# A change to a kernel

A Trainium2 kernel in Tile. Each change is traced through the code before it is run; then its result is given, and at the end why.

## The inputs

From the reference program:

~~~python
kernel_name = 'mk_sandwich_d2_jaxref_r8_67a172'
~~~

The reference program's inputs, by name, type and shape:

~~~text
L0_attn_x: float32 [16, 256, 128]
L0_attn_wq: float32 [128, 128]
L0_attn_wkv: float32 [256, 128]
L0_attn_wo: float32 [128, 128]
L0_attn_gamma: float32 [128]
L0_attn_beta: float32 [128]
L0_ffn_in_proj_w: float32 [384, 128]
L0_ffn_in_proj_b: float32 [384]
L0_ffn_out_w: float32 [128, 128]
L0_ffn_out_b: float32 [128]
L0_ffn_ln1_g: float32 [128]
L0_ffn_ln1_b: float32 [128]
L0_ffn_router_w: float32 [8, 128]
L0_ffn_router_b: float32 [8]
L0_ffn_w1: float32 [8, 128, 128]
L0_ffn_b1: float32 [8, 128]
L0_ffn_w2: float32 [8, 128, 128]
L0_ffn_b2: float32 [8, 128]
L0_ffn_ln2_g: float32 [128]
L0_ffn_ln2_b: float32 [128]
L1_attn_ln_g: float32 [128]
L1_attn_ln_b: float32 [128]
L1_attn_W_in: float32 [128, 256]
L1_attn_conv_w: float32 [128, 1, 4]
L1_attn_conv_b: float32 [128]
L1_attn_dt_w: float32 [128, 128]
L1_attn_dt_b: float32 [128]
L1_attn_B_w: float32 [128, 16]
L1_attn_C_w: float32 [128, 16]
L1_attn_log_A: float32 [128]
L1_attn_D_param: float32 [128]
L1_attn_W_out: float32 [128, 128]
L1_ffn_w1_w: float32 [512, 128]
L1_ffn_w1_s: float32 [512]
L1_ffn_w2_w: float32 [512, 128]
L1_ffn_w2_s: float32 [512]
L1_ffn_h1_w: float32 [512, 512]
L1_ffn_h1_s: float32 [512]
L1_ffn_h2_w: float32 [512, 512]
L1_ffn_h2_s: float32 [512]
L1_ffn_w3_w: float32 [128, 512]
L1_ffn_w3_s: float32 [128]
~~~

## The kernel

This version passes the check below. Parts that the changes do not touch are left out, as marked.

~~~python
import math
from contextlib import ExitStack
import concourse.bass as bass
import concourse.tile as tile
from concourse import mybir
from concourse.masks import make_identity
from concourse._compat import with_exitstack
F32 = mybir.dt.float32
F32R = mybir.dt.float32r
I32 = mybir.dt.int32
AF = mybir.ActivationFunctionType
ALU = mybir.AluOpType
AX = mybir.AxisListType
PSUM = bass.MemoryType.PSUM
P = 128
NS = 16
NH = 16
HD = 8
WIN = 16
NE = 8
DS = 16
KC = 4
G = 4
NG = NS // G
GN = G * P
EPS = 1e-5
def bc(ap, dims):
    return bass.AP(ap.tensor, ap.offset, [list(ap.ap[0])] + [list(d) for d in dims])
@with_exitstack
def sandwich_kernel(ctx: ExitStack, tc: tile.TileContext, I: dict, out: bass.AP):
    nc = tc.nc
# ... lines 32 to 46 stand in the diff
            nc.sync.dma_start(
                out=X[:, c, g * G : (g + 1) * G, :],
                in_=x[g * G : (g + 1) * G, c * P : (c + 1) * P, :].rearrange("n t d -> t n d"),
# ... lines 50 to 58 stand in the diff
        return t
    def load_row(name):
        n = I[name].shape[0]
# ... lines 62 to 115 stand in the diff
        for i in range(G):
            V.bn_stats(st[:, i, :], src[:, i, :])
        for i in range(G):
# ... lines 119 to 125 stand in the diff
            for i in range(G):
                S.activation(dst[:, i, :], src[:, i, :], AF.Identity, bias=nm[:, i : i + 1], scale=rs[:, i : i + 1])
        else:
            for i in range(G):
                V.tensor_scalar(
                    dst[:, i, :], src[:, i, :], mv[:, i, 0:1], rs[:, i : i + 1], ALU.subtract, ALU.mult
                )
    def affine(t, g_row, b_row):
        PL.tensor_tensor(t, t, row(g_row), ALU.mult)
        PL.tensor_tensor(t, t, row(b_row), ALU.add)
    def transposed(src):
        ps = mm_tile()
        for i in range(G):
# ... lines 139 to 145 stand in the diff
        xs = X[:, c, g * G : (g + 1) * G, :]
        norm(y, y if src is None else src, on_act=True)
# ... lines 148 to 157 stand in the diff
            n0 = g * G
            xn = g_tile("xn")
            norm(xn, X[:, c, n0 : n0 + G, :])
            ps = transposed(xn)
            xT = g_tile("xT")
            S.copy(flat(xT), ps)
            q = a2.tile([P, G, P], F32, tag="q", name="q")
            kp = a2.tile([P, G, WIN + P], F32, tag="kp", name="kp")
            vp = a2.tile([P, G, WIN + P], F32, tag="vp", name="vp")
            ps = mm_tile()
            PE.matmul(ps, lhsT=wqT, rhs=flat(xT), start=True, stop=True)
            S.copy(flat(q), ps)
            for w, t, tail in ((wkT, kp, k_tail), (wvT, vp, v_tail)):
                ps = mm_tile()
                PE.matmul(ps, lhsT=w, rhs=flat(xT), start=True, stop=True)
                S.copy(t[:, :, WIN:], ps.rearrange("p (g t) -> p g t", t=P))
                if c == 0:
                    PL.memset(t[:, :, 0:WIN], 0.0)
                    PL.tensor_copy(tail[:, n0 : n0 + G, :], t[:, :, P : P + WIN])
                else:
                    PL.tensor_copy(t[:, :, 0:WIN], tail[:, n0 : n0 + G, :])
            msgT = a2.tile([P, G, P], F32, tag="msgT", name="msgT")
            for j in range(G):
                pr = big.tile([P, WIN, P], F32, tag="pa", name="pr")
                PL.tensor_tensor(
                    pr, bc(q[:, j, :], [[0, WIN], [1, P]]), bc(kp[:, j, :], [[1, WIN], [1, P]]), ALU.mult
                )
# ... lines 185 to 191 stand in the diff
                    S.activation(
                        tf[:, 2 * r * GN : 2 * (r + 1) * GN],
                        ps.rearrange("p a b -> p (a b)"),
                        AF.Sigmoid,
                        scale=qk_scale,
                    )
                V.tensor_tensor(tau, tau, bc(vp[:, j, :], [[1, WIN], [1, P]]), ALU.mult)
                V.tensor_reduce(msgT[:, j, :], tau.rearrange("p w t -> p t w"), AX.X, ALU.add)
            ps = mm_tile()
            for j in range(G):
                PE.matmul(ps[:, j * P : (j + 1) * P], lhsT=msgT[:, j, :], rhs=woT, start=True, stop=True)
            y = g_tile("y")
            V.tensor_tensor(flat(y), ps, flat(xn), ALU.add)
            norm(y, y)
            affine(y, gamma, beta)
            residual(c, g, y)
        def cross_attention_and_experts(c):
            xn2 = a1.tile([P, NS, P], F32, tag="xn2", name="xn2")
            qkv = a1.tile([P, NS, 3 * P], F32, tag="qkv", name="qkv")
            for g in range(NG):
                xg = xn2[:, g * G : (g + 1) * G, :]
                norm(xg, X[:, c, g * G : (g + 1) * G, :])
                ps = transposed(xg)
                xT = g_tile("xT")
                S.copy(flat(xT), ps)
                for i in range(G):
                    ps = mm_tile()
                    PE.matmul(ps[:, : 3 * P], lhsT=xT[:, i, :], rhs=inT, start=True, stop=True)
                    V.tensor_tensor(qkv[:, g * G + i, :], ps[:, : 3 * P], in_b, ALU.add)
            for g in range(NG):
                ctx_t = attend(g, qkv)
                moe(c, g, xn2[:, g * G : (g + 1) * G, :], ctx_t)
        def attend(g, qkv):
            sc = a2.tile([P, G, NS, NH], F32, tag="sc", name="sc")
            for i in range(G):
                pr = big.tile([P, NS, P], F32, tag="pa", name="pr2")
                PL.tensor_tensor(pr, bc(qkv[:, g * G + i, 0:P], [[0, NS], [1, P]]), qkv[:, :, P : 2 * P], ALU.mult)
                V.tensor_reduce(
                    sc[:, i, :, :], pr.rearrange("p s (h d) -> p s h d", d=HD), AX.X, ALU.add
                )
            mx = small.tile([P, G, NH], F32, tag="mx", name="mx")
            over_s = sc.rearrange("p i s h -> p i h s")
            V.tensor_reduce(mx, over_s, AX.X, ALU.max)
            spread = bc(mx, [[NH, G], [0, NS], [1, NH]])
            V.tensor_tensor(sc, sc, spread, ALU.subtract)
            scf = sc.rearrange("p i s h -> p (i s h)")
            S.activation(scf, scf, AF.Exp, scale=qk_scale)
            sm = small.tile([P, G, NH], F32, tag="sm", name="sm")
            V.tensor_reduce(sm, over_s, AX.X, ALU.add)
            V.reciprocal(sm, sm)
            ct = a1.tile([P, G, P], F32, tag="ctx", name="ct")
            for i in range(G):
                pv = big.tile([P, NS, P], F32, tag="pb", name="pv")
                V.tensor_tensor(
                    pv.rearrange("p s (h d) -> p s h d", d=HD),
                    bc(sc[:, i, :, :], [[NH, NS], [1, NH], [0, HD]]),
                    qkv[:, :, 2 * P :].rearrange("p s (h d) -> p s h d", d=HD),
                    ALU.mult,
                )
                V.tensor_reduce(ct[:, i, :], pv.rearrange("p s c -> p c s"), AX.X, ALU.add)
            ct3 = ct.rearrange("p i (h d) -> p (i h) d", d=HD)
            PL.tensor_tensor(ct3, ct3, bc(sm, [[1, G * NH], [0, HD]]), ALU.mult)
            return ct
        def moe(c, g, xg, ct):
            ps = transposed(ct)
            cT = g_tile("xT")
            S.copy(flat(cT), ps)
            ps = mm_tile()
            for i in range(G):
                PE.matmul(ps[:, i * P : (i + 1) * P], lhsT=cT[:, i, :], rhs=outT, start=True, stop=True)
            h = a2.tile([P, G, P], F32, tag="h", name="h")
            V.tensor_tensor(flat(h), ps, flat(xg), ALU.add)
            PL.tensor_tensor(h, h, row(out_b), ALU.add)
            norm(h, h)
            affine(h, ln1_g, ln1_b)
            ps = transposed(h)
            hT = g_tile("xT")
            S.copy(flat(hT), ps)
            ps = mm_tile()
            for i in range(G):
                PE.matmul(ps[:, i * NE : (i + 1) * NE], lhsT=hT[:, i, :], rhs=routT, start=True, stop=True)
            pb = small.tile([P, G, NE], F32, tag="pb", name="pb")
            V.tensor_tensor(
                pb, ps[:, : G * NE].rearrange("p (i e) -> p i e", e=NE), bc(rout_b, [[0, G], [1, NE]]), ALU.add
            )
            r1 = small.tile([P, G], F32, tag="r1", name="r1")
            V.tensor_reduce(r1, pb, AX.X, ALU.max)
            V.tensor_tensor(pb, pb, bc(r1, [[1, G], [0, NE]]), ALU.subtract)
            S.activation(pb.rearrange("p i e -> p (i e)"), pb.rearrange("p i e -> p (i e)"), AF.Exp)
            r2 = small.tile([P, G], F32, tag="r2", name="r2")
            V.tensor_reduce(r2, pb, AX.X, ALU.add)
            V.reciprocal(r2, r2)
            V.tensor_tensor(pb, pb, bc(r2, [[1, G], [0, NE]]), ALU.mult)
            gt = small.tile([P, G, NE, NE], F32, tag="gt", name="gt")
            eq = small.tile([P, G, NE, NE], F32, tag="eq", name="eq")
            p_j = bc(pb, [[NE, G], [0, NE], [1, NE]])
            p_e = bc(pb, [[NE, G], [1, NE], [0, NE]])
            every = [[0, G], [NE, NE], [1, NE]]
            V.tensor_tensor(gt, p_j, p_e, ALU.is_gt)
            V.tensor_tensor(eq, p_j, p_e, ALU.is_equal)
            V.tensor_tensor(eq, eq, bc(before, every), ALU.mult)
            V.tensor_tensor(gt, gt, eq, ALU.add)
            sel = small.tile([P, G, NE], F32, tag="sel", name="sel")
            V.tensor_reduce(sel, gt, AX.X, ALU.add)
            V.tensor_scalar(sel, sel, 1.5, None, ALU.is_lt)
            V.tensor_tensor(eq, bc(sel, [[NE, G], [0, NE], [1, NE]]), bc(after, every), ALU.mult)
            mask = small.tile([P, G, NE], F32, tag="mask", name="mask")
            V.tensor_reduce(mask, eq, AX.X, ALU.add)
            V.tensor_scalar(mask, mask, 0.5, None, ALU.is_lt)
            V.tensor_tensor(mask, mask, sel, ALU.mult)
            ps = mm_tile()
            PE.transpose(ps[: G * NE, :P], mask.rearrange("p i e -> p (i e)"), ident)
            mT = small.tile([G * NE, P], F32, tag="mT", name="mT")
            V.tensor_copy(mT, ps[: G * NE, :P])
            ps = mm_tile()
            PE.matmul(ps, lhsT=mT, rhs=b2x.rearrange("p i c -> p (i c)"), start=True, stop=True)
            acc = g_tile("y")
            V.tensor_tensor(flat(acc), ps, flat(h), ALU.add)
            for e in range(NE):
                ps = mm_tile()
                PE.matmul(ps, lhsT=w1T[:, e, :], rhs=flat(hT), start=True, stop=True)
                he = a2.tile([P, G, P], F32, tag="he", name="he")
                S.activation(flat(he), ps, AF.Gelu, bias=b1T[:, e : e + 1])
                ps = mm_tile()
                for i in range(G):
                    PE.matmul(ps[:, i * P : (i + 1) * P], lhsT=he[:, i, :], rhs=w2T[:, e, :], start=True, stop=True)
                tm = a2.tile([P, G, P], F32, tag="tm", name="tm")
                V.tensor_tensor(
                    tm, ps.rearrange("p (i c) -> p i c", c=P), bc(mask[:, :, e : e + 1], [[NE, G], [0, P]]), ALU.mult
                )
                PL.tensor_tensor(acc, acc, tm, ALU.add)
            norm(acc, acc)
            affine(acc, ln2_g, ln2_b)
            residual(c, g, acc)
        for c in range(2):
            for g in range(NG):
                window_attention(c, g)
# ... lines 329 to 334 stand in the diff
    twr = {n: tw_pool.tile([P, k, o], F32R, name="r_" + n) for n, (k, o) in TW.items()}
    rest = const.tile([P, len(TW)], F32, name="rest")
    with tc.tile_pool(name="raw", bufs=1) as raw_pool:
        for i, (n, (k, o)) in enumerate(TW.items()):
            raw = raw_pool.tile([P, k, o], F32, name="raw_" + n)
            nc.gpsimd.dma_start(out=raw, in_=tern_src(n))
            r = twr[n].rearrange("p k o -> p (k o)")
            w = raw.rearrange("p k o -> p (k o)")
            V.tensor_copy(r, w)
            V.tensor_tensor(w, w, r.bitcast(F32), ALU.not_equal)
            V.tensor_reduce(rest[:, i : i + 1], w, AX.X, ALU.max)
    V.tensor_reduce(rest[:, 0:1], rest, AX.X, ALU.max)
    ps = ps_mm.tile([P, GN], F32, tag="mm", name="mm")
    PE.transpose(ps[0:1, :P], rest[:, 0:1], ident)
    V.tensor_reduce(rest[0:1, 1:2], ps[0:1, :P], AX.X, ALU.max)
# ... lines 350 to 443 stand in the diff
            norm(xn, X[:, c, n0 : n0 + G, :])
            ps = transposed(xn)
            if exact:
                xh = d1.tile([P, GN], F32R, tag="xh", name="xh")
                xl = d1.tile([P, GN], F32R, tag="xl", name="xl")
                S.copy(xh, ps)
                V.tensor_tensor(xl, ps, xh.bitcast(F32), ALU.subtract)
                parts = [[xh, xl]]
            else:
                xT = g_tile("xT")
                S.copy(flat(xT), ps)
                parts = [[flat(xT)]]
            def product(ps, w, o, parts):
                n = len(parts) * len(parts[0])
                i = 0
                for k, xs in enumerate(parts):
                    for xp in xs:
                        PE.matmul(ps, lhsT=w[:, k, o * P : (o + 1) * P], rhs=xp, start=(i == 0), stop=(i == n - 1))
                        i += 1
            def parts_of(o, f, hi, lo):
                if o % 2:
                    V.tensor_copy(hi[:, o, :], f)
                    PL.tensor_tensor(lo[:, o, :], f, hi[:, o, :].bitcast(F32), ALU.subtract)
                else:
                    S.copy(hi[:, o, :], f)
                    V.tensor_tensor(lo[:, o, :], f, hi[:, o, :].bitcast(F32), ALU.subtract)
            def layer(tag, unit, parts):
                if exact:
                    hi, lo = (d1.tile([P, 4, GN], F32R, tag=tag + t, name=tag + t) for t in "hl")
                    for o in range(4):
                        f = d1.tile([P, GN], F32, tag="f", name="f", bufs=4)
                        unit(o, f, parts)
                        parts_of(o, f, hi, lo)
                    return [[hi[:, k, :], lo[:, k, :]] for k in range(4)]
                f = d1.tile([P, 4, GN], F32, tag=tag + "h", name=tag)
                for o in range(4):
                    unit(o, f[:, o, :], parts)
                return [[f[:, k, :]] for k in range(4)]
            W = weights[exact]
            def gate(o, f, parts):
                pa, pb = mm_tile(), mm_tile()
                product(pa, W["tw1T"], o, parts)
                product(pb, W["tw2T"], o, parts)
                a = d1.tile([P, GN], F32, tag="a", name="a")
                S.activation(a, pa, AF.Silu, scale=s1[:, o : o + 1])
                V.scalar_tensor_tensor(f, pb, s2[:, o : o + 1], a, ALU.mult, ALU.mult)
            def hidden(wn, sc):
                def unit(o, f, parts):
                    ps = mm_tile()
                    product(ps, W[wn], o, parts)
                    S.activation(f, ps, AF.Gelu, scale=sc[:, o : o + 1])
                return unit
            parts = layer("u", gate, parts)
            parts = layer("v", hidden("th1T", sh1), parts)
            parts = layer("u", hidden("th2T", sh2), parts)
            ps = mm_tile()
            product(ps, W["tw3T"], 0, parts)
            yT = g_tile("xT")
            S.activation(flat(yT), ps, AF.Identity, scale=s3)
            ps = transposed(yT)
            y = g_tile("y")
            residual(c, g, y, ps.rearrange("p (j c) -> p j c", c=P))
            nc.sync.dma_start(
                out=out[n0 : n0 + G, c * P : (c + 1) * P, :].rearrange("n t d -> t n d"),
                in_=X[:, c, n0 : n0 + G, :],
            )
        weights = {True: twr}
        with tc.If(with_rest < 1) as is_exact:
            for c in range(2):
                for g in range(NG):
                    ffn(c, g, True)
        with is_exact.Else():
            with tc.tile_pool(name="raw2", bufs=1) as raw_pool:
                weights[False] = {n: load(n, [P, k, o], tern_src(n), nc.gpsimd, raw_pool) for n, (k, o) in TW.items()}
                for c in range(2):
                    for g in range(NG):
                        ffn(c, g, False)
def _arrays(d):
    import numpy as np
    f = lambda name: np.asarray(d[name])
    wkv = f("L0_attn_wkv").reshape(NH, 2, HD, P)
    a, b, s, t = "L0_attn_", "L0_ffn_", "L1_attn_", "L1_ffn_"
    got = {
        "x": f(a + "x"),
        "wqT": f(a + "wq").T,
        "wkT": wkv[:, 0].reshape(P, P).T,
        "wvT": wkv[:, 1].reshape(P, P).T,
        "woT": f(a + "wo").T,
        "gamma": f(a + "gamma"),
        "beta": f(a + "beta"),
        "inT": f(b + "in_proj_w").T,
        "in_b": f(b + "in_proj_b"),
        "outT": f(b + "out_w").T,
        "out_b": f(b + "out_b"),
        "ln1_g": f(b + "ln1_g"),
        "ln1_b": f(b + "ln1_b"),
        "ln2_g": f(b + "ln2_g"),
        "ln2_b": f(b + "ln2_b"),
        "routT": f(b + "router_w").T,
        "rout_b": f(b + "router_b"),
        "w1T": f(b + "w1").transpose(0, 2, 1),
        "w2T": f(b + "w2").transpose(0, 2, 1),
        "b1T": f(b + "b1").T,
        "b2": f(b + "b2"),
        "ln_g": f(s + "ln_g"),
        "ln_b": f(s + "ln_b"),
        "W_in": f(s + "W_in"),
        "conv_w": f(s + "conv_w").reshape(P, KC),
        "conv_b": f(s + "conv_b"),
        "dt_w": f(s + "dt_w"),
        "dt_b": f(s + "dt_b"),
        "B_w": f(s + "B_w"),
        "C_w": f(s + "C_w"),
        "log_A": f(s + "log_A"),
        "D": f(s + "D_param"),
        "W_out": f(s + "W_out"),
# ... lines 560 to 564 left out
        "s1": f(t + "w1_s").reshape(4, P).T,
        "s2": f(t + "w2_s").reshape(4, P).T,
        "sh1": f(t + "h1_s").reshape(4, P).T,
        "sh2": f(t + "h2_s").reshape(4, P).T,
        "s3": f(t + "w3_s"),
    }
    return {k: np.ascontiguousarray(v) for k, v in got.items()}
def kernel(**inputs):
# ... lines 573 to 576 left out
    for name, a in _arrays(inputs).items():
        arrays[f"in_{name}"] = a
        aps[name] = nc.dram_tensor(f"in_{name}", a.shape, mybir.dt.from_np(a.dtype), kind="ExternalInput").ap()
    out = nc.dram_tensor("out_0", (NS, 2 * P, P), F32, kind="ExternalOutput").ap()
# ... lines 581 to 584 left out
~~~

## The check

Each version is built for the chip and then run in the instruction-level simulator with its race detector on. The run must end, and the outputs must be finite and agree with the reference within bounds. A version can fail by a data race, a semaphore race, a deadlock, NaN or inf, wrong values, a read of memory that it has not written, or a refusal by the build. The simulator fills memory that was never written with NaN and refuses most reads of bytes that still belong to an earlier tile. Tile gives a tile its slot at its first write; tiles of one tag take their slots in the order in which the code first writes them, while other ready work may be reordered; a deadlock over slots is found when the kernel is built.

## Change 1, to the kernel above

~~~diff
--- before.py
+++ after.py
@@ -32,15 +32,13 @@
     V, S, PL, PE = nc.vector, nc.scalar, nc.gpsimd, nc.tensor
     x = I["x"]
     const = ctx.enter_context(tc.tile_pool(name="const", bufs=1))
-    grp = ctx.enter_context(tc.tile_pool(name="grp", bufs=3))
+    g_pool, w_pool = [None], [None]
     small = ctx.enter_context(tc.tile_pool(name="small", bufs=4))
-    ps_mm = ctx.enter_context(tc.tile_pool(name="ps_mm", bufs=3, space=PSUM))
-    ps_wide = ctx.enter_context(tc.tile_pool(name="ps_wide", bufs=2, space=PSUM))
-    ps_acc = ctx.enter_context(tc.tile_pool(name="ps_acc", bufs=1, space=PSUM))
+    ps_mm = ctx.enter_context(tc.tile_pool(name="ps_mm", bufs=6, space=PSUM))
     def mm_tile():
         return ps_mm.tile([P, GN], F32, tag="mm", name="mm")
-    def wide_tile():
-        return ps_wide.tile([P, 2, GN], F32, tag="wide", name="wide")
+    def wide_tile(wide_pool):
+        return wide_pool[0].tile([P, 2, GN], F32, tag="wide", name="wide")
     X = const.tile([P, 2, NS, P], F32, name="X")
     for c in range(2):
         for g in range(NG):
@@ -50,9 +48,10 @@
             )
     ident = const.tile([P, P], F32, name="ident")
     make_identity(nc, ident)
-    mhalf = const.tile([P, G], F32, name="mhalf")
+    mhalf = const.tile([P, NS], F32, name="mhalf")
     PL.memset(mhalf, -0.5)
-    def load(name, shape=None, src=None, q=None, pool=const):
+    def load(name, shape=None, src=None, q=None, pool=None):
+        pool = pool or w_pool[0]
         src = I[name] if src is None else src
         t = pool.tile(list(shape or src.shape), F32, name="c_" + name)
         (q or nc.scalar).dma_start(out=t, in_=src)
@@ -62,54 +61,19 @@
         return load(name, [P, n], I[name].partition_broadcast(P))
     def load_col(name):
         return load(name, [P, 1], I[name].rearrange("(p o) -> p o", o=1))
-    wqT, wkT, wvT, woT = (load(n) for n in ("wqT", "wkT", "wvT", "woT"))
-    gamma, beta = load_row("gamma"), load_row("beta")
-    heads = const.tile([P, P], F32, name="heads")
-    PL.memset(heads, 1.0)
-    h3 = heads.rearrange("p (h d) -> p h d", d=HD)
-    PL.affine_select(
-        out=h3, in_=h3, compare_op=ALU.is_ge, fill=0.0, base=0, pattern=[[-HD, NH], [0, HD]], channel_multiplier=1
-    )
-    PL.affine_select(
-        out=h3, in_=h3, compare_op=ALU.is_ge, fill=0.0, base=HD - 1, pattern=[[HD, NH], [0, HD]], channel_multiplier=-1
-    )
-    inT = load("inT")
-    in_b = load_row("in_b")
-    outT = load("outT")
-    out_b = load_row("out_b")
-    ln1_g, ln1_b, ln2_g, ln2_b = (load_row(n) for n in ("ln1_g", "ln1_b", "ln2_g", "ln2_b"))
-    routT = load("routT")
-    rout_b = load_row("rout_b")
-    w1T = load("w1T", [P, NE, P], I["w1T"].rearrange("e i o -> i e o"), nc.gpsimd)
-    w2T = load("w2T", [P, NE, P], I["w2T"].rearrange("e i o -> i e o"), nc.gpsimd)
-    b1T = load("b1T")
-    b2x = const.tile([G * NE, G, P], F32, name="b2x")
-    PL.memset(b2x, 0.0)
-    for i in range(G):
-        nc.gpsimd.dma_start(out=b2x[i * NE : (i + 1) * NE, i, :], in_=I["b2"])
-    before = const.tile([P, NE, NE], F32, name="before")
-    after = const.tile([P, NE, NE], F32, name="after")
-    PL.memset(before, 0.0)
-    PL.memset(after, 0.0)
-    for e in range(NE):
-        if e > 0:
-            PL.memset(before[:, e, 0:e], 1.0)
-        if e < NE - 1:
-            PL.memset(after[:, e, e + 1 : NE], 1.0)
-    ln_g, ln_b = load_col("ln_g"), load_col("ln_b")
-    W_in = load("W_in")
-    conv_w = load("conv_w")
-    conv_b, dt_b = load_col("conv_b"), load_col("dt_b")
-    dt_w, B_w, C_w = load("dt_w"), load("B_w"), load("C_w")
-    log_A, D_col = load_col("log_A"), load_col("D")
-    W_out = load("W_out")
-    s1, s2, sh1, sh2 = (load(n) for n in ("s1", "s2", "sh1", "sh2"))
-    s3 = load_col("s3")
-    negA = const.tile([P, 1], F32, name="negA")
-    S.activation(negA, log_A, AF.Exp)
-    V.tensor_scalar(negA, negA, -1.0, None, ALU.mult)
     def row(t, n=G):
         return bc(t, [[0, n], [1, P]])
+    def moments(st, n, rs):
+        m, var, t = (small.tile([P, n], F32, tag=f"{x}{n}", name=f"{x}{n}") for x in ("mom", "var", "tmp"))
+        V.tensor_tensor(t, st[:, :, 1], st[:, :, 4], ALU.subtract)
+        V.scalar_tensor_tensor(t, t, 0.25, t, ALU.mult, ALU.mult)
+        V.tensor_tensor(var, st[:, :, 2], st[:, :, 5], ALU.add)
+        V.scalar_tensor_tensor(var, var, 1.0 / P, t, ALU.mult, ALU.add)
+        V.tensor_tensor(m, st[:, :, 1], st[:, :, 4], ALU.add)
+        V.tensor_scalar(m, m, 0.5, None, ALU.mult)
+        PL.tensor_scalar(rs, var, 1.0, EPS, ALU.mult, ALU.add)
+        PL.tensor_tensor(rs, rs, mhalf[:, :n], ALU.pow)
+        return m, var, rs
     def norm(dst, src, on_act=False):
         st = small.tile([P, G, 6], F32, tag="st", name="st")
         mv = small.tile([P, G, 2], F32, tag="mv", name="mv")
@@ -119,7 +83,7 @@
             V.bn_aggr(mv[:, i, :], st[:, i, :])
         rs = small.tile([P, G], F32, tag="rs", name="rs")
         PL.tensor_scalar(rs, mv[:, :, 1], EPS, None, ALU.add)
-        PL.tensor_tensor(rs, rs, mhalf, ALU.pow)
+        PL.tensor_tensor(rs, rs, mhalf[:, :G], ALU.pow)
         if on_act:
             nm = small.tile([P, G], F32, tag="nm", name="nm")
             V.scalar_tensor_tensor(nm, mv[:, :, 0], -1.0, rs, ALU.mult, ALU.mult)
@@ -139,7 +103,7 @@
             PE.transpose(ps[:, i * P : (i + 1) * P], src[:, i, :], ident)
         return ps
     def g_tile(tag):
-        return grp.tile([P, G, P], F32, tag=tag, name=tag)
+        return g_pool[0].tile([P, G, P], F32, tag=tag, name=tag)
     def flat(t):
         return t.rearrange("p g d -> p (g d)")
     def residual(c, g, y, src=None):
@@ -148,10 +112,49 @@
         PL.tensor_tensor(xs, xs, y, ALU.add)
     qk_scale = 1.0 / math.sqrt(HD)
     with (
+        tc.tile_pool(name="w0", bufs=1) as w0,
         tc.tile_pool(name="a1", bufs=1) as a1,
         tc.tile_pool(name="a2", bufs=2) as a2,
+        tc.tile_pool(name="a3", bufs=3) as a3,
         tc.tile_pool(name="big", bufs=3) as big,
+        tc.tile_pool(name="ps_wide", bufs=1, space=PSUM) as ps_wide,
     ):
+        wide_pool = [ps_wide]
+        g_pool[0], w_pool[0] = a3, w0
+        wqT, wkT, wvT, woT = (load(n) for n in ("wqT", "wkT", "wvT", "woT"))
+        gamma, beta = load_row("gamma"), load_row("beta")
+        heads = w0.tile([P, P], F32, name="heads")
+        PL.memset(heads, 1.0)
+        h3 = heads.rearrange("p (h d) -> p h d", d=HD)
+        PL.affine_select(
+            out=h3, in_=h3, compare_op=ALU.is_ge, fill=0.0, base=0, pattern=[[-HD, NH], [0, HD]], channel_multiplier=1
+        )
+        PL.affine_select(
+            out=h3, in_=h3, compare_op=ALU.is_ge, fill=0.0, base=HD - 1, pattern=[[HD, NH], [0, HD]], channel_multiplier=-1
+        )
+        inT = load("inT")
+        in_b = load_row("in_b")
+        outT = load("outT")
+        out_b = load_row("out_b")
+        ln1_g, ln1_b, ln2_g, ln2_b = (load_row(n) for n in ("ln1_g", "ln1_b", "ln2_g", "ln2_b"))
+        routT = load("routT")
+        rout_b = load_row("rout_b")
+        w1T = load("w1T", [P, NE, P], I["w1T"].rearrange("e i o -> i e o"), nc.gpsimd)
+        w2T = load("w2T", [P, NE, P], I["w2T"].rearrange("e i o -> i e o"), nc.gpsimd)
+        b1T = load("b1T")
+        b2x = w0.tile([G * NE, G, P], F32, name="b2x")
+        PL.memset(b2x, 0.0)
+        for i in range(G):
+            nc.gpsimd.dma_start(out=b2x[i * NE : (i + 1) * NE, i, :], in_=I["b2"])
+        before = w0.tile([P, NE, NE], F32, name="before")
+        after = w0.tile([P, NE, NE], F32, name="after")
+        PL.memset(before, 0.0)
+        PL.memset(after, 0.0)
+        for e in range(NE):
+            if e > 0:
+                PL.memset(before[:, e, 0:e], 1.0)
+            if e < NE - 1:
+                PL.memset(after[:, e, e + 1 : NE], 1.0)
         k_tail = a1.tile([P, NS, WIN], F32, name="k_tail")
         v_tail = a1.tile([P, NS, WIN], F32, name="v_tail")
         def window_attention(c, g):
@@ -185,7 +188,7 @@
                 tau = big.tile([P, WIN, P], F32, tag="pb", name="tau")
                 prf, tf = flat(pr), flat(tau)
                 for r in range(2):
-                    ps = wide_tile()
+                    ps = wide_tile(wide_pool)
                     for h in range(2):
                         o = (2 * r + h) * GN
                         PE.matmul(ps[:, h, :], lhsT=heads, rhs=prf[:, o : o + GN], start=True, stop=True)
@@ -329,6 +332,23 @@
         for c in range(2):
             cross_attention_and_experts(c)
     tw_pool = ctx.enter_context(tc.tile_pool(name="tw", bufs=1))
+    w1 = ctx.enter_context(tc.tile_pool(name="w1", bufs=1))
+    w_pool[0] = w1
+    ln_g, ln_b = load_col("ln_g"), load_col("ln_b")
+    W_in = load("W_in")
+    conv_w = load("conv_w")
+    conv_b, D_col = load_col("conv_b"), load_col("D")
+    dt_b = load_row("dt_b")
+    dtB_w = w1.tile([P, P + DS], F32, name="dtB_w")
+    nc.scalar.dma_start(out=dtB_w[:, 0:P], in_=I["dt_w"])
+    nc.scalar.dma_start(out=dtB_w[:, P:], in_=I["B_w"])
+    B_w, C_w = load("B_w"), load("C_w")
+    W_out = load("W_out")
+    s1, s2, sh1, sh2 = (load(n) for n in ("s1", "s2", "sh1", "sh2"))
+    s3 = load_col("s3")
+    negA = load_row("log_A")
+    S.activation(negA, negA, AF.Exp)
+    V.tensor_scalar(negA, negA, -1.0, None, ALU.mult)
     TW = {"tw1T": (1, 4 * P), "tw2T": (1, 4 * P), "th1T": (4, 4 * P), "th2T": (4, 4 * P), "tw3T": (4, P)}
     def tern_src(n):
         return I[n].rearrange("(k p) o -> p k o", p=P)
@@ -350,94 +370,262 @@
     wide_bits = const.tile([1, 1], I32, name="wide_bits")
     V.tensor_copy(wide_bits, rest[0:1, 1:2])
     with_rest = nc.values_load(wide_bits[0:1, 0:1], min_val=0, max_val=1)
-    with tc.tile_pool(name="b1", bufs=1) as b1, tc.tile_pool(name="b2", bufs=2) as b2:
-        bcw = b1.tile([P, DS, 2, P], F32, name="bcw")
-        V.tensor_copy(bcw[:, :, 0, :], bc(B_w, [[1, DS], [0, P]]))
-        V.tensor_copy(bcw[:, :, 1, :], bc(C_w, [[1, DS], [0, P]]))
+    with (
+        tc.tile_pool(name="b1", bufs=1) as b1,
+        tc.tile_pool(name="b2", bufs=2) as b2,
+        tc.tile_pool(name="bd", bufs=1) as bd,
+        tc.tile_pool(name="bg", bufs=2) as bg,
+        tc.tile_pool(name="bp", bufs=1, space=PSUM) as bp,
+    ):
+        TS = 16
+        HALF = (8, 4, 2, 1)
+        g_pool[0] = bg
+        min_f = b1.tile([P, 4, P], F32, name="min_f")
+        mout_f = b1.tile([P, 4 * 64 + P], F32, name="mout_f")
+        mg = b1.tile([P, 4, 64], F32, name="mg")
+        PL.memset(min_f, 1.0)
+        PL.memset(mout_f, 1.0)
+        PL.memset(mg, 1.0)
+        def keep(v, base, ch, pattern):
+            PL.affine_select(
+                out=v, in_=v, compare_op=ALU.is_ge, fill=0.0, base=base, pattern=pattern, channel_multiplier=ch
+            )
+        for i, h in enumerate(HALF):
+            nb, w = P // (2 * h), 2 * h
+            if h > 1:
+                v = min_f[:, i, :].rearrange("p (b x) -> p b x", x=w)
+                keep(v, -1, 1, [[-w, nb], [-1, w]])
+                keep(v, h - 1, -1, [[w, nb], [0, w]])
+            v = mout_f[:, 64 * i : 64 * i + 64].rearrange("p (b y) -> p b y", y=h)
+            keep(v, -h, 1, [[-w, nb], [0, h]])
+            keep(v, h, -1, [[w, nb], [1, h]])
+            v = mg[:, i, :].rearrange("p (b y) -> p b y", y=h)
+            keep(v, 0, 1, [[-w, nb], [0, h]])
+            keep(v, h - 1, -1, [[w, nb], [0, h]])
+        v = min_f[:, 3, :].rearrange("p (n x) -> p n x", x=TS)
+        keep(v, -1, 1, [[-TS, 8], [-1, TS]])
+        keep(v, TS - 1, -1, [[TS, 8], [0, TS]])
+        v = mout_f[:, 256:].rearrange("p (n x) -> p n x", x=TS)
+        keep(v, 0, 1, [[-TS, 8], [0, TS]])
+        keep(v, 0, -1, [[TS, 8], [1, TS]])
+        same = b1.tile([P, 8], F32, name="same")
+        PL.memset(same, 1.0)
+        keep(same, 0, 1, [[-TS, 8]])
+        keep(same, TS - 1, -1, [[TS, 8]])
+        m_in = b1.tile([P, 4, P], F32R, name="m_in")
+        m_out = b1.tile([P, 4 * 64 + P], F32R, name="m_out")
+        m_same = b1.tile([P, 8, TS], F32R, name="m_same")
+        V.tensor_copy(flat(m_in), flat(min_f))
+        V.tensor_copy(m_out, mout_f)
+        V.tensor_copy(m_same, bc(same, [[1, 8], [0, TS]]))
+        C_rep = b1.tile([P, 8, DS], F32, name="C_rep")
+        V.tensor_copy(C_rep, bc(C_w, [[0, 8], [1, DS]]))
+        C_rep = flat(C_rep)
         x_tail = b1.tile([P, NS, KC - 1], F32, name="x_tail")
-        carry = b1.tile([P, NS, DS], F32, name="carry")
-        def state_space(c, g):
-            n0 = g * G
-            xn = g_tile("xn")
-            norm(xn, X[:, c, n0 : n0 + G, :])
-            xl = g_tile("y")
-            norm(xl, xn)
-            ps = transposed(xl)
-            xT = g_tile("xT")
-            V.tensor_scalar(flat(xT), ps, ln_g, ln_b, ALU.mult, ALU.add)
-            xp = b1.tile([P, G, KC - 1 + P], F32, tag="xp", name="xp")
-            ps = mm_tile()
-            PE.matmul(ps, lhsT=W_in[:, 0:P], rhs=flat(xT), start=True, stop=True)
-            S.copy(xp[:, :, KC - 1 :], ps.rearrange("p (g t) -> p g t", t=P))
-            if c == 0:
-                PL.memset(xp[:, :, 0 : KC - 1], 0.0)
-                PL.tensor_copy(x_tail[:, n0 : n0 + G, :], xp[:, :, P : P + KC - 1])
-            else:
+        xs_h = [b2.tile([P, 2, 8, P], F32, tag="xs", name="xs") for _ in range(2)]
+        sz_h = [b2.tile([P, NS, P], F32, tag="sz", name="sz") for _ in range(2)]
+        rs_h = [b2.tile([P, NS], F32, tag="rs_h", name="rs_h") for _ in range(2)]
+        PL.memset(x_tail, 0.0)
+        def ssm_in(c):
+            st = small.tile([P, NS, 6], F32, tag="st16", name="st16", bufs=2)
+            for n in range(NS):
+                V.bn_stats(st[:, n, :], X[:, c, n, :])
+            m, var, rs = moments(st, NS, rs_h[c])
+            k = small.tile([P, NS], F32, tag="k16", name="k16")
+            V.tensor_tensor(k, rs, rs, ALU.mult)
+            V.tensor_tensor(k, k, var, ALU.mult)
+            PL.tensor_scalar(k, k, 1.0, EPS, ALU.mult, ALU.add)
+            PL.tensor_tensor(k, k, mhalf, ALU.pow)
+            V.tensor_tensor(k, k, rs, ALU.mult)
+            for g in range(NG):
+                n0 = g * G
+                xl = g_tile("xl")
+                for i in range(G):
+                    V.tensor_scalar(
+                        xl[:, i, :], X[:, c, n0 + i, :], m[:, n0 + i : n0 + i + 1], k[:, n0 + i : n0 + i + 1],
+                        ALU.subtract, ALU.mult,
+                    )
+                ps = transposed(xl)
+                xT = g_tile("xT")
+                S.activation(flat(xT), ps, AF.Identity, bias=ln_b, scale=ln_g)
+                xp = bg.tile([P, G, KC - 1 + P], F32, tag="xp", name="xp")
+                ps = mm_tile()
+                PE.matmul(ps, lhsT=W_in[:, 0:P], rhs=flat(xT), start=True, stop=True)
                 PL.tensor_copy(xp[:, :, 0 : KC - 1], x_tail[:, n0 : n0 + G, :])
-            ps = mm_tile()
-            PE.matmul(ps, lhsT=W_in[:, P : 2 * P], rhs=flat(xT), start=True, stop=True)
-            sz = b2.tile([P, GN], F32, tag="sz", name="sz")
-            S.activation(sz, ps, AF.Silu)
-            xs = b2.tile([P, G, P], F32, tag="xs", name="xs")
-            V.tensor_scalar(xs, xp[:, :, 0:P], conv_w[:, 0:1], conv_b, ALU.mult, ALU.add)
-            for k in range(1, KC):
-                V.scalar_tensor_tensor(xs, xp[:, :, k : k + P], conv_w[:, k : k + 1], xs, ALU.mult, ALU.add)
-            xsf = flat(xs)
-            S.activation(xsf, xsf, AF.Silu)
-            ps = mm_tile()
-            PE.matmul(ps, lhsT=dt_w, rhs=xsf, start=True, stop=True)
-            v, e, w, l = (b1.tile([P, GN], F32, tag=t, name=t) for t in ("sp_v", "sp_e", "sp_w", "sp_l"))
-            V.tensor_scalar(v, ps, dt_b, None, ALU.add)
+                S.copy(xp[:, :, KC - 1 :], ps.rearrange("p (g t) -> p g t", t=P))
+                if c == 0:
+                    PL.tensor_copy(x_tail[:, n0 : n0 + G, :], xp[:, :, P : P + KC - 1])
+                ps = mm_tile()
+                PE.matmul(ps, lhsT=W_in[:, P : 2 * P], rhs=flat(xT), start=True, stop=True)
+                S.activation(flat(sz_h[c][:, n0 : n0 + G, :]), ps, AF.Silu)
+                cv = g_tile("cv")
+                V.tensor_scalar(cv, xp[:, :, 0:P], conv_w[:, 0:1], conv_b, ALU.mult, ALU.add)
+                for k_ in range(1, KC):
+                    V.scalar_tensor_tensor(cv, xp[:, :, k_ : k_ + P], conv_w[:, k_ : k_ + 1], cv, ALU.mult, ALU.add)
+                S.activation(
+                    xs_h[c][:, g // 2, :, (g % 2) * 64 : (g % 2) * 64 + 64].rearrange("p k (n t) -> p n k t", t=TS),
+                    cv.rearrange("p n (k t) -> p n k t", t=TS),
+                    AF.Silu,
+                )
+        state = {}
+        def ssm_quad(c, q, quad):
+            sz = sz_h[c][:, q * 8 : q * 8 + 8, quad * 64 : quad * 64 + 64]
+            xs = xs_h[c][:, q, quad * 4 : quad * 4 + 4, :]
+            xs_k = flat(xs)
+            y = bd.tile([P, 4, P], F32, tag="y", name="y", bufs=2)
+            ps = mm_tile()
+            PE.matmul(ps[0:DS, :], lhsT=B_w, rhs=xs_k, start=True, stop=True)
+            BT = bd.tile([DS, 4, P], F32, tag="BT", name="BT")
+            S.copy(flat(BT), ps[0:DS, :])
+            ps = mm_tile()
+            PE.matmul(ps, lhsT=C_rep, rhs=xs_k, start=True, stop=True)
+            CT = bd.tile([DS, 4, P], F32, tag="CT", name="CT")
+            S.copy(flat(CT), ps[0:DS, :])
+            Cm = bd.tile([P, 4, P], F32, tag="Cm", name="Cm", bufs=2)
+            V.tensor_tensor(
+                Cm.rearrange("p k (n t) -> p k n t", t=TS),
+                ps.rearrange("p (k n t) -> p k n t", n=8, t=TS),
+                bc(same, [[0, 4], [1, 8], [0, TS]]),
+                ALU.mult,
+            )
+            pd = bp.tile([P, 2, GN], F32, tag="pd", name="pd")
+            for i in range(4):
+                o = pd[:, i // 2, (i % 2) * 144 : (i % 2) * 144 + 144]
+                PE.matmul(o, lhsT=xs[:, i, :], rhs=dtB_w, start=True, stop=True)
+            pd4 = bc(pd, [[GN, 2], [144, 2], [1, P]])
+            v = bd.tile([P, 2, 2, P], F32, tag="sp_v", name="sp_v")
+            V.tensor_tensor(v, pd4, bc(dt_b, [[0, 2], [0, 2], [1, P]]), ALU.add)
+            Bm = bd.tile([P, 4, 8, DS], F32, tag="Bm", name="Bm", bufs=2)
+            for i in range(2):
+                V.tensor_tensor(
+                    Bm[:, 2 * i : 2 * i + 2, :, :],
+                    bc(pd[:, i, P:], [[144, 2], [0, 8], [1, DS]]),
+                    bc(same, [[0, 2], [1, 8], [0, DS]]),
+                    ALU.mult,
+                )
+            v = v.rearrange("p a b d -> p (a b d)")
+            e, w = (bd.tile([P, GN], F32, tag=t, name=t) for t in ("sp_e", "sp_w"))
             S.activation(e, v, AF.Abs)
             S.activation(e, e, AF.Exp, scale=-1.0)
             V.tensor_scalar(w, e, 1.0, None, ALU.add)
-            S.activation(l, w, AF.Ln)
             V.scalar_tensor_tensor(e, w, 1.0, e, ALU.subtract, ALU.subtract)
-            V.reciprocal(w, w)
-            PL.tensor_tensor(e, e, w, ALU.mult)
-            PL.tensor_tensor(l, l, e, ALU.subtract)
-            V.scalar_tensor_tensor(v, v, 0.0, l, ALU.max, ALU.add)
-            dec = b2.tile([P, G, P], F32, tag="dec", name="dec")
-            V.tensor_scalar(flat(dec), v, negA, 0.0, ALU.mult, ALU.min)
-            S.activation(flat(dec), flat(dec), AF.Exp)
-            u = b2.tile([P, GN], F32, tag="u", name="u")
-            PL.tensor_tensor(u, v, xsf, ALU.mult)
-            py = ps_acc.tile([P, GN], F32, tag="py", name="py")
-            for s in range(DS):
-                ps = wide_tile()
-                for k in range(2):
-                    PE.matmul(ps[:, k, :], lhsT=bcw[:, s, k, :], rhs=xsf, start=True, stop=True)
-                cb = b2.tile([P, GN], F32, tag="cb", name="cb")
-                S.copy(cb, ps[:, 1, :])
-                ub = b2.tile([P, G, P], F32, tag="ub", name="ub")
-                V.tensor_tensor(flat(ub), u, ps[:, 0, :], ALU.mult)
-                hs = b2.tile([P, G, P], F32, tag="hs", name="hs", bufs=3)
-                for j in range(G):
-                    V.tensor_tensor_scan(
-                        hs[:, j, :],
-                        dec[:, j, :],
-                        ub[:, j, :],
-                        0.0 if c == 0 else carry[:, n0 + j, s : s + 1],
-                        ALU.mult,
-                        ALU.add,
+            S.activation(w, w, AF.Ln)
+            V.scalar_tensor_tensor(v, v, 0.0, e, ALU.max, ALU.subtract)
+            PL.tensor_tensor(v, v, w, ALU.add)
+            dtA = bd.tile([P, GN], F32, tag="dtA", name="dtA")
+            V.scalar_tensor_tensor(
+                dtA.rearrange("p (k d) -> p k d", d=P), v.rearrange("p (k d) -> p k d", d=P), 0.0, row(negA),
+                ALU.max, ALU.mult,
+            )
+            ah, al = (bd.tile([P, GN], F32R, tag=t, name=t, bufs=2) for t in ("ah", "al"))
+            S.copy(ah, dtA)
+            PL.tensor_tensor(al, dtA, ah.bitcast(F32), ALU.subtract)
+            ps = mm_tile()
+            for i in range(4):
+                PE.transpose(ps[:, i * P : (i + 1) * P], xs[:, i, :], ident)
+            u = bd.tile([P, 4, P], F32, tag="u", name="u", bufs=2)
+            V.tensor_tensor(flat(u), v, ps, ALU.mult)
+            vs = []
+            for i in range(4):
+                ps = mm_tile()
+                PE.matmul(ps, lhsT=m_in[:, i, :], rhs=ah, start=True, stop=False)
+                PE.matmul(ps, lhsT=m_in[:, i, :], rhs=al, start=False, stop=True)
+                t = bd.tile([P, 4, P], F32, tag=f"v{i}", name=f"v{i}", bufs=2)
+                S.activation(flat(t), ps, AF.Exp)
+                PL.tensor_tensor(t, t, u, ALU.mult)
+                vs.append(t)
+            ps = mm_tile()
+            PE.matmul(ps, lhsT=flat(m_same), rhs=ah, start=True, stop=False)
+            PE.matmul(ps, lhsT=flat(m_same), rhs=al, start=False, stop=True)
+            dec = bd.tile([P, 4, P], F32, tag="dec", name="dec", bufs=2)
+            S.activation(flat(dec), ps, AF.Exp)
+            ps = mm_tile()
+            for i in range(4):
+                PE.matmul(ps[:, i * P : (i + 1) * P], lhsT=BT[:, i, :], rhs=CT[:, i, :], start=True, stop=True)
+            Gm = bd.tile([P, 4, 4 * 64 + P], F32, tag="Gm", name="Gm", bufs=2)
+            for j, h in enumerate(HALF):
+                nb = 64 // h
+                V.tensor_tensor(
+                    Gm[:, :, 64 * j : 64 * j + 64].rearrange("p k (b y) -> p k b y", y=h),
+                    bass.AP(ps.tensor, ps[:, h : h + 1].offset, [list(ps.ap[0]), [P, 4], [2 * h, nb], [1, h]]),
+                    bc(mg[:, j, :], [[0, 4], [h, nb], [1, h]]),
+                    ALU.mult,
+                )
+            V.tensor_tensor(
+                Gm[:, :, 256:], ps.rearrange("p (k t) -> p k t", t=P), bc(ident, [[0, 4], [1, P]]), ALU.mult
+            )
+            pr = bd.tile([P, 4, 4 * 64 + P], F32, tag="pr", name="pr")
+            for i in range(4):
+                ps = mm_tile()
+                cols = slice(i * P, (i + 1) * P)
+                PE.matmul(ps[:, :384], lhsT=ah[:, cols], rhs=m_out, start=True, stop=False)
+                PE.matmul(ps[:, :384], lhsT=al[:, cols], rhs=m_out, start=False, stop=True)
+                E = bd.tile([P, 384], F32, tag="E", name="E", bufs=3)
+                S.activation(E, ps[:, :384], AF.Exp)
+                ps = mm_tile()
+                H = state.get(q)
+                for j in range(3):
+                    PE.matmul(
+                        ps[:, 64 * j : 64 * j + 64], lhsT=vs[j][:, i, :], rhs=Gm[:, i, 64 * j : 64 * j + 64],
+                        start=True, stop=True,
                     )
-                if c == 0:
-                    PL.tensor_copy(carry[:, n0 : n0 + G, s : s + 1], hs[:, :, P - 1 : P])
-                hc = b2.tile([P, GN], F32, tag="hc", name="hc")
-                PL.tensor_tensor(hc, flat(hs), cb, ALU.mult)
-                PE.matmul(py, lhsT=ident, rhs=hc, start=(s == 0), stop=(s == DS - 1))
-            V.scalar_tensor_tensor(xsf, xsf, D_col, py, ALU.mult, ALU.add)
-            PL.tensor_tensor(xsf, xsf, sz, ALU.mult)
+                PE.matmul(ps[:, 192:256], lhsT=u[:, i, :], rhs=Gm[:, i, 192:256], start=True, stop=True)
+                PE.matmul(ps[:, 384:512], lhsT=u[:, i, :], rhs=Gm[:, i, 256:384], start=True, stop=True)
+                n_pr = 256
+                if H is not None:
+                    PE.matmul(ps[:, 256:384], lhsT=H, rhs=Cm[:, i, :], start=True, stop=True)
+                    n_pr = 384
+                V.tensor_tensor(pr[:, i, :n_pr], ps[:, :n_pr], E[:, :n_pr], ALU.mult)
+                V.scalar_tensor_tensor(y[:, i, :], xs[:, i, :], D_col, ps[:, 384:512], ALU.mult, ALU.add)
+                first = H is None
+                if not (c == 1 and quad == 1 and i == 3):
+                    ps = mm_tile()
+                    PE.matmul(
+                        ps[:, :P], lhsT=Bm[:, i, :, :].rearrange("p n s -> p (n s)"), rhs=vs[3][:, i, :],
+                        start=True, stop=True,
+                    )
+                    Hn = bd.tile([P, P], F32, tag="H", name="H", bufs=4)
+                    if first:
+                        V.tensor_copy(Hn, ps[:, :P])
+                    else:
+                        V.tensor_tensor(Hn, H, dec[:, i, :], ALU.mult)
+                        V.tensor_tensor(Hn, Hn, ps[:, :P], ALU.add)
+                    state[q] = Hn
+                if first:
+                    PL.memset(pr[:, i, 256:384], 0.0)
+            PL.tensor_tensor(y, y, pr[:, :, 256:], ALU.add)
+            for j, h in enumerate(HALF):
+                yv = y.rearrange("p k (b x) -> p k b x", x=2 * h)[:, :, :, h:]
+                PL.tensor_tensor(
+                    yv, yv, pr[:, :, 64 * j : 64 * j + 64].rearrange("p k (b y) -> p k b y", y=h), ALU.add
+                )
+            PL.tensor_tensor(
+                sz.rearrange("p n (k t) -> p k n t", t=TS),
+                y.rearrange("p k (n t) -> p k n t", t=TS),
+                sz.rearrange("p n (k t) -> p k n t", t=TS),
+                ALU.mult,
+            )
+        def ssm_out(c, g):
+            n0 = g * G
             ps = mm_tile()
             for j in range(G):
-                PE.matmul(ps[:, j * P : (j + 1) * P], lhsT=xs[:, j, :], rhs=W_out, start=True, stop=True)
+                PE.matmul(ps[:, j * P : (j + 1) * P], lhsT=sz_h[c][:, n0 + j, :], rhs=W_out, start=True, stop=True)
             y = g_tile("y")
-            V.tensor_tensor(flat(y), ps, flat(xn), ALU.add)
+            for j in range(G):
+                V.scalar_tensor_tensor(
+                    y[:, j, :], X[:, c, n0 + j, :], rs_h[c][:, n0 + j : n0 + j + 1], ps[:, j * P : (j + 1) * P],
+                    ALU.mult, ALU.add,
+                )
             residual(c, g, y)
         for c in range(2):
+            ssm_in(c)
+            for quad in range(2):
+                for q in range(2):
+                    ssm_quad(c, q, quad)
             for g in range(NG):
-                state_space(c, g)
-    with tc.tile_pool(name="d1", bufs=2) as d1:
+                ssm_out(c, g)
+    with tc.tile_pool(name="d1", bufs=2) as d1, tc.tile_pool(name="dg", bufs=2) as dg:
+        g_pool[0] = dg
         def ffn(c, g, exact):
             n0 = g * G
             xn = g_tile("xn")
~~~

### Trace

1. Hunks in order.
   - Pools: `grp` goes, `g_pool`/`w_pool` hold the current pool. `ps_mm` grows to 6 banks. `ps_wide` becomes local with one 2-bank slot; `ps_acc` goes.
   - `mhalf` becomes [P,16]; `load` picks `w_pool[0]`.
   - Weights move to `w0` and `w1`; `moments` is new; `norm` slices `mhalf`.
   - The state-space part becomes `ssm_in`, `ssm_quad`, `ssm_out` with masks, F32R pairs, tags in `b1`, `b2`, `bd`, `bg` and the PSUM pool `bp`.
   - `dt_b` and `log_A` become rows; `dtB_w` [P,144] is new. The ffn takes `dg`.

2. PSUM. First phase: 6 + 2 = 8 banks. `ps_wide` closes with its block, then `bp` takes 2 banks: 8 again. The ffn uses 6. It fits.

3. Is a name used before it exists? `w_pool[0] = w0` precedes the first `load`, and `w_pool[0] = w1` precedes `ln_g`. `before`, `after`, `b2x` and `heads` are written in `w0` before use. `g_pool` is set to `a3`, `bg`, `dg` ahead of each phase's `g_tile`. The Else branch passes `raw_pool` itself. Closed.

4. SBUF in the state-space phase, bytes per partition, rounded to 32.
   - `const`: 16384+512+64+32+32 = 17024.
   - `small`: 3712*4 + 64*4*4 + 384*2 = 16640.
   - `tw` 22528; `w1` about 3584; `b1` 9440.
   - `b2`: 2*(8192+8192+64) = 32896.
   - `bg`: 2*(4*2048+2096), about 20600.
   - `bd`: y 4096, BT 2048, CT 2048, Cm 4096, sp_v 2048, Bm 4096, sp_e+sp_w 4096, dtA 2048, ah+al 8192, u 4096, v0..v3 16384, dec 4096, Gm 12288, pr 6144, E 4608, H 2048 = 82432.
   
   The total is about 205150, against about 208 KiB. It fits with over 7 KiB spare. The attention phase, with `w0` about 20.5 KB, `a1` 36864, `a2` 37888, `a3` 18432 and `big` 49152, comes to about 195 KB.

5. `moments`. The code reads fields 1 and 4 as half means and 2 and 5 as count times variance. With 64 elements per half, var = (M2e+M2o)/128 + 0.25*(me-mo)^2, which is `1.0 / P` and `0.25` exactly. The Trainium skill does not give the `bn_stats` layout; the formula is self-consistent for count, mean, M2. The second norm has variance var*rs^2, so `k` = rs*(var*rs^2+EPS)^-0.5 is right.

6. Convolution tail. `x_tail` is zeroed. At c = 0 the head of `xp` reads zeros, then the last 3 columns are stored to the group's `x_tail`. At c = 1 they are read back and not overwritten. Tile orders the read, then the write, of the same bytes. Closed.

7. `xs_h` layout [P, q, k, (n t)]: g = 0 writes q 0 columns 0..63, g = 1 writes 64..127, g = 2 and 3 the same for q = 1. Both views are [4,8,16]. `sz` stays [n, token]; its quad slice of 8 n by 64 tokens matches [k,n,t] = [4,8,16]. Every byte read was written by `ssm_in`.

8. Masks, h = 8, w = 16, b = 1. `min_f`: first keep gives p > 16+x, second p <= 23: decay from after s to the end of the lower half. `mout_f`: p >= 24 and p <= 24+y: decay up to t. `mg`: p in 16..23. For h = 1 no input decay is needed and `u` is used; `min_f[:, 3, :]` instead holds the chunk-end mask p > 16n+x, p <= 16n+15. The last 128 columns of `mout_f` are the inclusive sum from the chunk start. The tree covers each pair s < t once, and `ident` covers s = t. All exponents are sums of non-positive `dtA`, so no overflow.

9. Is `pd` read where unwritten? The matmuls fill columns 0..143 and 144..287 of each bank. `pd4` reads 0..127 and 144..271; `Bm` reads 128..143 and 272..287. Written. Each `start=True` clears only bits, as the Trainium skill's "PSUM — Partial Sum Buffer" says; no group is open in that bank, so finished columns keep their data. The same holds for the products packed in one `ps`.

10. `Gm` reads offset h + 128k + 2h*b + y; at h = 8 the last is 8+384+112+7 = 511. In bounds. `BT` and `CT` use partitions 0..15 as K = 16.

11. State. `Bm` transposed times `vs[3]` gives [(n s), d]; `m_same` gives the chunk decay on partition 16n+s, correct because DS = TS = 16. `Cm` masks (n' s) against n, so H times `Cm` gives [d, tokens]. E columns 256..383 carry the matching decay. On the first chunk V writes 256 columns of `pr` and `PL.memset(pr[:, i, 256:384], 0.0)` fills the rest before the add. Closed.

12. Can tag `H` deadlock with `bufs=4`? q0 of quad 0 writes H0..H3, and H3 stays live through q1's H4..H7. H4, H5 and H6 take the slots of H0..H2; H7 needs a slot while H3 is held. H4's readers finish when H5 is formed and the matmul on H4 is done, so its slot is free. Tile allocates from a free pool, so H7 does not need H3's slot. At most two kept states and one new one are needed. Only a strict rotation would block here.

13. Other tags: `xs`, `sz`, `rs_h` have exactly two tiles for two slots. `v0`..`v3`, `u`, `dec`, `Gm` end within their quad. Six `mm` slots never hold a tile awaiting a later one.

14. Softplus: `e` becomes (w-1)-e, and v = max(v,0) - e + ln w. The missing division by w touches only a rounding-size term. `ah`+`al` split `dtA`, and the masks of 0 and 1 are exact, so F32R costs little. `u` = dt*x with x transposed is [token, d]. Fine.

15. Operand rules: `PL` reads only SBUF (`al` from `dtA` and `ah`); each V operation has at most one PSUM input; matmul outputs stay within a bank; F32R meets F32R. `S` reading `ps[0:DS]` and V reading `ps` share a bank, which Tile serializes.

16. `ssm_out` uses X*rs in place of (X-m)*rs. The missing term m*rs is constant along the token's 128 features, and `residual` normalises y, subtracting the mean. It cancels. X of half c changes only after these reads.

17. Weighing: no certain fault. The riskiest new access is the H state held across the other q's four allocations; the free pool, with H4 released once H5 is formed, closes it. The `bn_stats` field order is second. The forecast is that the version passes.

Verdict before the run: it passes the check (chance of passing: 85 in 100).

### Result

The version passed the check.

## Why change 1 passed

A near version was refused by the build:

~~~text
ValueError: Not enough space for pool "bg" with 8 kb per partition, max_allocated=0 in MemoryType.SB. There was 1.03125 kb per partition left
  Pool allocated at kernel.py:373
  line 765, in kernel: sandwich_kernel(tc, aps, out)
~~~

From that version to this one (the hunks that bear on the fault; 2 others are left out):

~~~diff
--- before.py
+++ after.py
@@ -61,53 +62,4 @@
     def load_col(name):
         return load(name, [P, 1], I[name].rearrange("(p o) -> p o", o=1))
-    wqT, wkT, wvT, woT = (load(n) for n in ("wqT", "wkT", "wvT", "woT"))
-    gamma, beta = load_row("gamma"), load_row("beta")
-    heads = const.tile([P, P], F32, name="heads")
-    PL.memset(heads, 1.0)
-    h3 = heads.rearrange("p (h d) -> p h d", d=HD)
-    PL.affine_select(
-        out=h3, in_=h3, compare_op=ALU.is_ge, fill=0.0, base=0, pattern=[[-HD, NH], [0, HD]], channel_multiplier=1
-    )
-    PL.affine_select(
-        out=h3, in_=h3, compare_op=ALU.is_ge, fill=0.0, base=HD - 1, pattern=[[HD, NH], [0, HD]], channel_multiplier=-1
-    )
-    inT = load("inT")
-    in_b = load_row("in_b")
-    outT = load("outT")
-    out_b = load_row("out_b")
-    ln1_g, ln1_b, ln2_g, ln2_b = (load_row(n) for n in ("ln1_g", "ln1_b", "ln2_g", "ln2_b"))
-    routT = load("routT")
-    rout_b = load_row("rout_b")
-    w1T = load("w1T", [P, NE, P], I["w1T"].rearrange("e i o -> i e o"), nc.gpsimd)
-    w2T = load("w2T", [P, NE, P], I["w2T"].rearrange("e i o -> i e o"), nc.gpsimd)
-    b1T = load("b1T")
-    b2x = const.tile([G * NE, G, P], F32, name="b2x")
-    PL.memset(b2x, 0.0)
-    for i in range(G):
-        nc.gpsimd.dma_start(out=b2x[i * NE : (i + 1) * NE, i, :], in_=I["b2"])
-    before = const.tile([P, NE, NE], F32, name="before")
-    after = const.tile([P, NE, NE], F32, name="after")
-    PL.memset(before, 0.0)
-    PL.memset(after, 0.0)
-    for e in range(NE):
-        if e > 0:
-            PL.memset(before[:, e, 0:e], 1.0)
-        if e < NE - 1:
-            PL.memset(after[:, e, e + 1 : NE], 1.0)
-    ln_g, ln_b = load_col("ln_g"), load_col("ln_b")
-    W_in = load("W_in")
-    conv_w = load("conv_w")
-    conv_b, D_col = load_col("conv_b"), load_col("D")
-    dt_b = load_row("dt_b")
-    dtB_w = const.tile([P, P + DS], F32, name="dtB_w")
-    nc.scalar.dma_start(out=dtB_w[:, 0:P], in_=I["dt_w"])
-    nc.scalar.dma_start(out=dtB_w[:, P:], in_=I["B_w"])
-    B_w, C_w = load("B_w"), load("C_w")
-    W_out = load("W_out")
-    s1, s2, sh1, sh2 = (load(n) for n in ("s1", "s2", "sh1", "sh2"))
-    s3 = load_col("s3")
-    negA = load_row("log_A")
-    S.activation(negA, negA, AF.Exp)
-    V.tensor_scalar(negA, negA, -1.0, None, ALU.mult)
     def row(t, n=G):
         return bc(t, [[0, n], [1, P]])
@@ -161,4 +113,5 @@
     qk_scale = 1.0 / math.sqrt(HD)
     with (
+        tc.tile_pool(name="w0", bufs=1) as w0,
         tc.tile_pool(name="a1", bufs=1) as a1,
         tc.tile_pool(name="a2", bufs=2) as a2,
@@ -168,5 +121,39 @@
     ):
         wide_pool = [ps_wide]
-        g_pool[0] = a3
+        g_pool[0], w_pool[0] = a3, w0
+        wqT, wkT, wvT, woT = (load(n) for n in ("wqT", "wkT", "wvT", "woT"))
+        gamma, beta = load_row("gamma"), load_row("beta")
+        heads = w0.tile([P, P], F32, name="heads")
+        PL.memset(heads, 1.0)
+        h3 = heads.rearrange("p (h d) -> p h d", d=HD)
+        PL.affine_select(
+            out=h3, in_=h3, compare_op=ALU.is_ge, fill=0.0, base=0, pattern=[[-HD, NH], [0, HD]], channel_multiplier=1
+        )
+        PL.affine_select(
+            out=h3, in_=h3, compare_op=ALU.is_ge, fill=0.0, base=HD - 1, pattern=[[HD, NH], [0, HD]], channel_multiplier=-1
+        )
+        inT = load("inT")
+        in_b = load_row("in_b")
+        outT = load("outT")
+        out_b = load_row("out_b")
+        ln1_g, ln1_b, ln2_g, ln2_b = (load_row(n) for n in ("ln1_g", "ln1_b", "ln2_g", "ln2_b"))
+        routT = load("routT")
+        rout_b = load_row("rout_b")
+        w1T = load("w1T", [P, NE, P], I["w1T"].rearrange("e i o -> i e o"), nc.gpsimd)
+        w2T = load("w2T", [P, NE, P], I["w2T"].rearrange("e i o -> i e o"), nc.gpsimd)
+        b1T = load("b1T")
+        b2x = w0.tile([G * NE, G, P], F32, name="b2x")
+        PL.memset(b2x, 0.0)
+        for i in range(G):
+            nc.gpsimd.dma_start(out=b2x[i * NE : (i + 1) * NE, i, :], in_=I["b2"])
+        before = w0.tile([P, NE, NE], F32, name="before")
+        after = w0.tile([P, NE, NE], F32, name="after")
+        PL.memset(before, 0.0)
+        PL.memset(after, 0.0)
+        for e in range(NE):
+            if e > 0:
+                PL.memset(before[:, e, 0:e], 1.0)
+            if e < NE - 1:
+                PL.memset(after[:, e, e + 1 : NE], 1.0)
         k_tail = a1.tile([P, NS, WIN], F32, name="k_tail")
         v_tail = a1.tile([P, NS, WIN], F32, name="v_tail")
@@ -346,4 +333,21 @@
             cross_attention_and_experts(c)
     tw_pool = ctx.enter_context(tc.tile_pool(name="tw", bufs=1))
+    w1 = ctx.enter_context(tc.tile_pool(name="w1", bufs=1))
+    w_pool[0] = w1
+    ln_g, ln_b = load_col("ln_g"), load_col("ln_b")
+    W_in = load("W_in")
+    conv_w = load("conv_w")
+    conv_b, D_col = load_col("conv_b"), load_col("D")
+    dt_b = load_row("dt_b")
+    dtB_w = w1.tile([P, P + DS], F32, name="dtB_w")
+    nc.scalar.dma_start(out=dtB_w[:, 0:P], in_=I["dt_w"])
+    nc.scalar.dma_start(out=dtB_w[:, P:], in_=I["B_w"])
+    B_w, C_w = load("B_w"), load("C_w")
+    W_out = load("W_out")
+    s1, s2, sh1, sh2 = (load(n) for n in ("s1", "s2", "sh1", "sh2"))
+    s3 = load_col("s3")
+    negA = load_row("log_A")
+    S.activation(negA, negA, AF.Exp)
+    V.tensor_scalar(negA, negA, -1.0, None, ALU.mult)
     TW = {"tw1T": (1, 4 * P), "tw2T": (1, 4 * P), "th1T": (4, 4 * P), "th2T": (4, 4 * P), "tw3T": (4, P)}
     def tern_src(n):
@@ -371,5 +375,5 @@
         tc.tile_pool(name="b2", bufs=2) as b2,
         tc.tile_pool(name="bd", bufs=1) as bd,
-        tc.tile_pool(name="bg", bufs=1) as bg,
+        tc.tile_pool(name="bg", bufs=2) as bg,
         tc.tile_pool(name="bp", bufs=1, space=PSUM) as bp,
     ):
@@ -418,9 +422,9 @@
         V.tensor_copy(C_rep, bc(C_w, [[0, 8], [1, DS]]))
         C_rep = flat(C_rep)
-        xp_t = b1.tile([P, NS, KC - 1 + P], F32, name="xp_t")
+        x_tail = b1.tile([P, NS, KC - 1], F32, name="x_tail")
         xs_h = [b2.tile([P, 2, 8, P], F32, tag="xs", name="xs") for _ in range(2)]
         sz_h = [b2.tile([P, NS, P], F32, tag="sz", name="sz") for _ in range(2)]
         rs_h = [b2.tile([P, NS], F32, tag="rs_h", name="rs_h") for _ in range(2)]
-        PL.memset(xp_t[:, :, 0 : KC - 1], 0.0)
+        PL.memset(x_tail, 0.0)
         def ssm_in(c):
             st = small.tile([P, NS, 6], F32, tag="st16", name="st16", bufs=2)
@@ -445,10 +449,11 @@
                 xT = g_tile("xT")
                 S.activation(flat(xT), ps, AF.Identity, bias=ln_b, scale=ln_g)
-                xp = xp_t[:, n0 : n0 + G, :]
+                xp = bg.tile([P, G, KC - 1 + P], F32, tag="xp", name="xp")
                 ps = mm_tile()
                 PE.matmul(ps, lhsT=W_in[:, 0:P], rhs=flat(xT), start=True, stop=True)
-                if c == 1:
-                    PL.tensor_copy(xp[:, :, 0 : KC - 1], xp[:, :, P : P + KC - 1])
+                PL.tensor_copy(xp[:, :, 0 : KC - 1], x_tail[:, n0 : n0 + G, :])
                 S.copy(xp[:, :, KC - 1 :], ps.rearrange("p (g t) -> p g t", t=P))
+                if c == 0:
+                    PL.tensor_copy(x_tail[:, n0 : n0 + G, :], xp[:, :, P : P + KC - 1])
                 ps = mm_tile()
                 PE.matmul(ps, lhsT=W_in[:, P : 2 * P], rhs=flat(xT), start=True, stop=True)
@@ -556,5 +561,5 @@
                 PE.matmul(ps[:, :384], lhsT=ah[:, cols], rhs=m_out, start=True, stop=False)
                 PE.matmul(ps[:, :384], lhsT=al[:, cols], rhs=m_out, start=False, stop=True)
-                E = bd.tile([P, 384], F32, tag="E", name="E", bufs=2)
+                E = bd.tile([P, 384], F32, tag="E", name="E", bufs=3)
                 S.activation(E, ps[:, :384], AF.Exp)
                 ps = mm_tile()
~~~

The rule, from the message: a pool must fit in the SBUF bytes left while the outer pools are open. It was most easily broken at the state-space pools. There the near version had `bd` open and asked for `bg` while `const` still held the attention and expert weights (20576 bytes by recount), and `b1` held `xp_t` at 8384 bytes. Its `bg` with `bufs=1` wanted `xl`, `xT`, `cv` and `y`, 4*2048 = 8192 bytes: the "8 kb" of the message. The printed tiles leave 1216 bytes against the 208 KiB of the Trainium skill's SBUF page; the message says 1.03125 kb, 1056 bytes. The 160 bytes between are not explained by the printed lines.

`tc.tile_pool(name="w0", bufs=1) as w0` keeps it right: those weights end with the attention block, before `b1` to `bg` open. `x_tail` at 192 bytes replaces `xp_t`, freeing 8192 more. The version spends part of this on `bg` with `bufs=2` plus the `xp` tag (20608 bytes) and on a third `E` (1536 more), and totals 205152 of about 208 KiB. `w1` keeps only 3584 bytes of later weights. The tail stays correct because `x_tail` is stored at c = 0 and read at c = 1.

On a chip. No chip run of this version is shown, and a pass in the simulator leaves that open.

The trace in hindsight. The forecast was right. Step 4 decided it: its state-space parts recount to 205152 bytes, about 7,700 under the limit. It did not sum the ffn phase, where `d1`, `dg` and `raw2` also fit, about 180600 bytes. Step 5 rested on a guess at the `bn_stats` field layout; the values passing supports it. Step 12 leaned on slots coming from a free pool; the build settles that the `H` tag does not deadlock with `bufs=4`. The dropped mean of step 16 cancels in the following norm, and the dropped division of step 14 is rounding-sized.

To carry over. When phases of a kernel hold large pools in turn, add up every pool open at the tightest point, outer weights included, and where the sum does not fit, see whether weights used in one phase only can live in a pool that closes with it.
